# A change to a kernel

A Trainium2 kernel in raw Bass. Each change is traced through the code before it is run; then its result is given, and at the end why.

## The inputs

From the reference program:

~~~python
kernel_name = 'mk_gnn_resnorm_d4_gnn_r16_df1ee5'
~~~

The reference program's inputs, by name, type and shape:

~~~text
x: float32 [6250, 128]
src: int32 [106250]
dst: int32 [106250]
edge_attr_128: float32 [106250, 128]
edge_attr_3: float32 [106250, 3]
L0_gnn_W: float32 [128, 128]
L0_gnn_attn_l: float32 [128]
L0_gnn_attn_r: float32 [128]
L1_gnn_global_feat: float32 [1, 128]
L1_gnn_W_c: float32 [384, 128]
L1_gnn_b_c: float32 [128]
L1_gnn_W1: float32 [128, 128]
L1_gnn_b1: float32 [128]
L1_gnn_W2: float32 [128, 128]
L1_gnn_b2: float32 [128]
L1_gnn_W3: float32 [128, 128]
L1_gnn_b3: float32 [128]
L2_gnn_W1: float32 [128, 128]
L2_gnn_as1: float32 [128]
L2_gnn_ad1: float32 [128]
L2_gnn_We1: float32 [3, 128]
L2_gnn_ae1: float32 [128]
L2_gnn_b1: float32 [128]
L2_gnn_g1: float32 [128]
L2_gnn_be1: float32 [128]
L2_gnn_W2: float32 [128, 128]
L2_gnn_as2: float32 [128]
L2_gnn_ad2: float32 [128]
L2_gnn_We2: float32 [3, 128]
L2_gnn_ae2: float32 [128]
L2_gnn_b2: float32 [128]
L2_gnn_g2: float32 [128]
L2_gnn_be2: float32 [128]
L2_gnn_W3: float32 [128, 128]
L2_gnn_as3: float32 [128]
L2_gnn_ad3: float32 [128]
L2_gnn_We3: float32 [3, 128]
L2_gnn_ae3: float32 [128]
L2_gnn_b3: float32 [128]
L2_gnn_g3: float32 [128]
L2_gnn_be3: float32 [128]
L3_gnn_W1: float32 [5, 128, 128]
L3_gnn_b1: float32 [5, 128]
L3_gnn_W2: float32 [5, 128, 128]
L3_gnn_b2: float32 [5, 128]
L3_gnn_bn1_g: float32 [5, 128]
L3_gnn_bn1_b: float32 [5, 128]
L3_gnn_bn2_g: float32 [5, 128]
L3_gnn_bn2_b: float32 [5, 128]
L3_gnn_bn3_g: float32 [5, 128]
L3_gnn_bn3_b: float32 [5, 128]
~~~

## The kernel

This version passes the check below. Parts that the changes do not touch are left out, as marked.

~~~python
from contextlib import ExitStack
import concourse.bass as bass
from concourse import mybir
F32 = mybir.dt.float32
BF16 = mybir.dt.bfloat16
F16 = mybir.dt.float16
F32R = mybir.dt.float32r
I32 = mybir.dt.int32
ALU = mybir.AluOpType
ACT = mybir.ActivationFunctionType
AX = mybir.AxisListType
P = 128
N = 6250
E = 106250
D = 128
NB = -(-N // P)
GB = 5
NBP = -(-NB // (2 * GB)) * 2 * GB
NP = NBP * P
W = 4
TE = W * P
T = -(-E // TE)
TP = T + 1
U = 16
NG = 8
RT = 16
# ... lines 27 to 30 left out
K = -(-(T + NB - 1) // U) * U
KJ = -(-K // P)
KP = KJ * P
KW = KP * W
# ... lines 35 to 38 left out
PE_LAG, DVE_LAG, ACT_LAG = 7, 8, 6
# ... lines 40 to 43 left out
FIRST = 14
EARLY = 86
STORED = T // 2
RUN = 16
NV = -(-(W * T) // RUN)
NH = 3
PAIR = 2
C = D + 4
DEN, FS, MAX, ER = 0, 1, D + 1, D + 2
R = D + 1
RC = D + 2
# ... lines 55 to 61 left out
ET = W * T
DUMP = NB * P
BINS = NB + 1
HT = ET // 2
# ... lines 66 to 68 left out
RG = 4
# ... lines 70 to 74 left out
AT = -(-E // P)
# ... lines 76 to 88 left out
GROUPS = -(-NB // GS)
XE = 3
X0 = 2 * GROUPS - 2
assert X0 + -(-NB // XE) + 2 < NB
PAD_DST = NBP * P
L2VECS = ("b", "g", "be")
GVECS = ("b1", "b2", "bn1_g", "bn1_b", "bn2_g", "bn2_b", "bn3_g", "bn3_b")
def build(nc, a, out):
    ctx = ExitStack()
    with ctx:
        pe, dve, act, pool, sp = nc.tensor, nc.vector, nc.scalar, nc.gpsimd, nc.sync
        def sb(name, cols, dt=F32, parts=P):
# ... lines 101 to 107 stand in the diff
        mask_rows = dram("mask_rows", (KP + NG, P, TE), BF16)
        tail_rows = dram("tail_rows", (L1U * P, D))
        gat_rows = dram("gat_rows", (NP, RC))
        gathered = dram("gathered_0", (T // PAIR, P, PAIR * W * RC))
        sums_t = dram("sums_t", (P, NP))
        by_src = dram("by_src", (ET * P, RC))
        counts = dram("counts", ((NB + 1) * P * NWIN, WD), F16)
        adj = counts.rearrange("(i p w) c -> i p (w c)", p=P, w=NWIN)
        of_steps = dram("of_steps", (2, P, AK))
        step_rows = dram("step_rows", (2, AK), I32)
        joint = dram("joint", (1, 1))
        joint_at = dram("joint_at", (1, 1), I32)
        sorted_ids = dram("sorted_ids", (ET, 2 * P))
        X = sb("x_nodes", NBP * D)
        XTa = sb("xT_a", NP)
        XTb = sb("xT_b", NP)
        ident = sb("ident", P)
# ... lines 125 to 129 left out
        vec = sb("vectors", 128)
        aff = sb("affine", 2)
# ... lines 132 to 135 left out
        rows5 = [sb(f"rows5_{h}", GB * D) for h in range(2)]
        Wcur = sb("w_cur", D + 2)
# ... lines 138 to 140 left out
        er0 = sb("er_0", NBP)
# ... lines 142 to 145 left out
        S = gsb("state", NBP * C)
# ... lines 147 to 151 left out
        src_cols = gsb("src_cols", ET)
        dst_cols = gsb("dst_cols", ET)
        Wext = gsb("w_ext", 4 * (D + 2))
        src_idx = gsb("src_idx", ET, I32)
        extra = gsb("extra_counts", NV * NBP, F16)
        staging = gsb("gat_stage", 2 * GB * RC)
        gst = [staging[:, h * GB * RC:(h + 1) * GB * RC] for h in range(2)]
        al_cols = gsb("al_cols", 4 * KW + AHEAD * W)
        ring = gsb("ring", RT * W * RC)
# ... lines 161 to 172 left out
        PS = ctx.enter_context(nc.psum_tensor("ps", [P, 8 * 512], F32))
# ... lines 174 to 198 left out
        def end_phase(pool_dmas=()):
            for name, count in pool_dmas:
                pool.wait_ge(q[name], count)
            if pool_dmas:
                pool.dma_reset(sem_range)
            nc.all_engine_barrier(sems_to_clear=sem_range)
        def settled(eng):
            eng.sem_inc(q["open"], 1)
        class Serial:
            def __init__(self):
                self.counts = {"chain": 0, "load2": 0}
                self.last = ()
            def wait(self, eng):
                for name in self.last:
                    eng.wait_ge(q[name], self.counts[name])
            def together(self, *steps):
                for eng in {id(eng): eng for eng, *_ in steps}.values():
                    self.wait(eng)
                after = set()
                for eng, ins, *inc in steps:
                    name = "load2" if eng is pool and inc else "chain"
                    ins().then_inc(q[name], *(inc or [1]))
                    self.counts[name] += (inc or [1])[0]
                    after.add(name)
                self.last = tuple(sorted(after))
            def __call__(self, *step):
                self.together(step)
        def xb(t, c=D):
            return t[:, :].rearrange("p (b c) -> p b c", c=c)
        Xb, Sb = xb(X), xb(S, C)
        Sf = Sb[:, :, FS:FS + D]
        row = lambda v: v.rearrange("(a n) -> a n", a=1)
        col = lambda v: v.rearrange("(n a) -> n a", a=1)
        VB = {}
        def vcol(name):
            if name not in VB:
# ... lines 235 to 240 stand in the diff
                                           fill=1.0, base=0, pattern=[[-1, P]], channel_multiplier=1))
        s(pool, lambda: pool.iota(iota_p[:, :], pattern=[[0, 1]], base=0, channel_multiplier=1,
                                  allow_small_or_imprecise_dtypes=True))
# ... lines 244 to 283 stand in the diff
            load(Wst[:, i * D:(i + 1) * D], w)
        load(vcol("gf"), a["L1_gnn_global_feat"].rearrange("a n -> n a"))
        for v in ("b_c", "b1", "b2", "b3"):
            load(vcol("L1" + v), col(a["L1_gnn_" + v]))
        for l in range(3):
            for v in L2VECS:
                load(vcol(f"L2{v}{l}"), col(a[f"L2_gnn_{v}{l + 1}"]))
        g0 = len(VB)
        for l in range(GIN):
            for v in GVECS:
# ... lines 294 to 348 stand in the diff
        s(dve, lambda: dve.tensor_copy(XTb[0:1, 3072:3072 + T], firsts))
        s(dve, lambda: dve.tensor_tensor(start_row[:, 0:T], start_row[:, 0:T], XTb[0:1, 3072:3072 + T], ALU.add))
        s(dve, lambda: dve.memset(start_row[:, T:TP], float(T + NB - 1)))
# ... lines 352 to 375 stand in the diff
        s(dve, lambda: dve.tensor_copy(dlocB, dlocR))
# ... lines 377 to 395 stand in the diff
        s(dve, lambda: dve.tensor_scalar(tabR[:, 2 * KJ:3 * KJ], tcol, float(T - 1), 1.0, ALU.min, ALU.add))
        s(dve, lambda: dve.tensor_copy(tI, tcol))
        s(dve, lambda: dve.tensor_scalar(tI, tI, RT - 1, None, ALU.bitwise_and))
        s(dve, lambda: dve.tensor_copy(tabR[:, KJ:2 * KJ], tI))
        s(dve, lambda: dve.tensor_scalar(tabR[:, KJ:2 * KJ], tabR[:, KJ:2 * KJ], float(W * RC), None, ALU.mult))
        s(pe, lambda: pe.transpose(PS[0:3 * KJ, 0:P], tabR, ident[:, :]))
        s(dve, lambda: dve.tensor_copy(rows5[0][0:3 * KJ, 0:P].bitcast(I32), PS[0:3 * KJ, 0:P]))
        steptab = XTb[0:1, 0:3 * KP].bitcast(I32)
        s.together(*[(sp, lambda r=r, o=r * KP: sp.dma_start(
            steptab[:, o:o + KP].rearrange("a (j p) -> a j p", p=P),
            rows5[0][r * KJ:(r + 1) * KJ, 0:P].bitcast(I32)), 16) for r in range(3)])
        rowtab = lambda r, o, n=K: steptab[:, r * KP + o:r * KP + o + n]
        of_row = lambda t, c, i: t[:, :].rearrange("a (k c) -> a k c", c=c)[:, :, i]
        s.together((dve, lambda: dve.memset(act_tab[:, :], 0)), (dve, lambda: dve.memset(dve_tab[:, :], 0)),
                   (dve, lambda: dve.memset(pe_tab[:, :], 0)))
        s(dve, lambda: dve.memset(of_row(act_tab, 2, 1), T))
        s.together(*[(dve, lambda t=t, c=c, i=i, r=r, lead=lead: dve.tensor_copy(
            of_row(t, c, i)[:, PAD - lead:PAD - lead + K], rowtab(r, 0)))
            for t, c, wanted in ((act_tab, 2, ACT_ROWS), (dve_tab, 4, DVE_ROWS), (pe_tab, 1, PE_ROWS)) for i, (r, lead) in enumerate(wanted)])
        s(dve, lambda: dve.memset(change, 0.0))
# ... lines 416 to 423 stand in the diff
        for l in range(3):
            w0 = VB[f"We{l}0"]
            s(pe, lambda: pe.matmul(PS[:, 3 * l:3 * l + 3], vcol(f"ae{l}").to_broadcast([P, P]),
# ... lines 427 to 449 stand in the diff
            hits = [XTa[:, i * size:(i + 1) * size] for i in range(15)] + \
                [XTb[:, i * size:(i + 1) * size] for i in range(15)] + \
                [ring[:, i * size:(i + 1) * size] for i in range(20)]
            hit = [v.bitcast(BF16) for v in hits]
            assert len(hit) >= BINS
            block = al_cols[:, 0:HT].bitcast(BF16)
            strip = al_cols[:, 416:512].bitcast(BF16)
            earlier = al_cols[:, 512:576].bitcast(BF16)
            choose = al_cols[:, 576:608].bitcast(F16)
            below, lower = al_cols[:, 640:768], al_cols[:, 768:896]
            count, cum = S[:, ET:2 * ET], S[:, 5 * KW:5 * KW + ET]
# ... lines 461 to 466 left out
            def constants():
# ... lines 468 to 473 left out
                s.wait(pe)
                s.wait(dve)
            def count_bins():
# ... lines 477 to 483 left out
                m.then_inc(q["product"], 1)
# ... lines 485 to 492 left out
            def bin_starts():
                dve.wait_ge(q["product"], 1)
# ... lines 495 to 505 left out
            def rank_bins():
                s.wait(pe)
                for b in range(BINS):
                    if b >= 4:
                        pe.wait_ge(q["summed"], b - 3)
                    for h in range(2):
                        to = PS[:, b % 4 * 1024 + h * 512:b % 4 * 1024 + h * 512 + HT]
# ... lines 513 to 532 left out
        def edge_scores(s):
            def to_cols(src, dst):
                s.together(*[(pe, lambda i=i: pe.transpose(PS[:, 2048 + i * P:2048 + (i + 1) * P],
                                                           src[:, i * P:(i + 1) * P], ident[:, :]))
                             for i in range(KJ * W)])
                s(dve, lambda: dve.tensor_copy(dst.rearrange("p (j k w) -> p j w k", j=KJ, w=W),
                                               PS[:, 2048:2048 + KW].rearrange("p (j w k) -> p j w k", j=KJ, w=W)))
# ... lines 540 to 549 left out
        def extra_counts(s):
# ... lines 551 to 569 left out
            def make(v):
                if v == 0:
                    s.wait(act)
                if v >= 8:
                    act.wait_ge(q["product"], v - 7)
# ... lines 575 to 579 left out
            for r in range(NV):
                for i in range(masks_before(r), masks_before(r + 1)):
                    make_masks(i)
                dve.wait_ge(q["product"], (r + 1) * RUN)
                dve.tensor_copy(extra[:, r * NBP:(r + 1) * NBP], PS[:, r % 4 * 512:r % 4 * 512 + NBP]
                                ).then_inc(q["evac"], 1)
            for v in range(ET):
# ... lines 587 to 590 left out
                pe.matmul(PS[:, r % 4 * 512:r % 4 * 512 + NBP], one[v % 8][:, 0:P], one[v % 8][:, P:size],
                          start=v % RUN == 0, stop=v % RUN == RUN - 1).then_inc(q["product"], 1)
# ... lines 593 to 595 left out
        def masks_before(r):
            groups = ET // L1U
            return 0 if r == 0 else min(NMADE, LATE - BEGIN + (r - 1) * RUN * (groups - LATE) // ET)
        def load_numbers(i):
            b = i % MADE
            if i >= MADE:
                sp.wait_ge(q[f"st{b}"], 16 * (i // MADE))
            sp.dma_start(made[b].rearrange("p (s e) -> p s e", e=TE),
                         dloc_rows[i * MS:(i + 1) * MS, :].rearrange("(a s) e -> a s e", a=1)
                         .to_broadcast([P, MS, TE])).then_inc(q[f"dl{b}"], 16)
# ... lines 606 to 609 left out
        def store_masks(i):
            b = i % MADE
            sp.wait_ge(q["m_ready"], i + 1)
            sp.dma_start(mask_rows[i * MS:(i + 1) * MS, :, :].rearrange("s p e -> p s e"),
                         made[b].rearrange("p (s e) -> p s e", e=TE)).then_inc(q[f"st{b}"], 16)
        def sort_rows():
# ... lines 616 to 622 left out
            for g in range(n):
# ... lines 624 to 628 left out
                src = rows_of[g * L1U * P:(g + 1) * L1U * P, :] if g < n - 1 else tail_rows
                for eng in (sp, act):
                    if g >= RG:
                        eng.wait_ge(q[f"rows{b}"], 16 * L1U * (g // RG))
                sp.dma_start(buf(b)[:, :, 0:D], tiled(src)).then_inc(q[f"ld{b}"], 16)
# ... lines 634 to 637 left out
                for o, t in ((D, src_cols), (D + 1, dst_cols)):
                    act.activation(buf(b)[:, :, o], t[:, g * L1U:(g + 1) * L1U], ACT.Copy).then_inc(q["stage"], 1)
# ... lines 640 to 643 left out
                pool.wait_ge(q["stage"], 2 * (g + 1))
# ... lines 645 to 650 left out
            for b in range(MADE):
                sp.wait_ge(q[f"st{b}"], 16 * len(range(b, NMADE, MADE)))
# ... lines 653 to 718 left out
        def adjacency_steps():
# ... lines 720 to 785 left out
            full = AT // P
# ... lines 787 to 812 left out
            s.wait(sp)
# ... lines 814 to 820 left out
        def turn():
            with pe.Fori(0, HALF) as it:
                for h in range(2):
                    pe.wait_ge(q["stage"], it * 2 + h + 1)
                    pe.wait_ge(q["evac"], it * 2 + h + 1)
                    for u in range(GB):
                        pe.transpose(PS[:, h * 1024 + u * D:h * 1024 + (u + 1) * D],
                                     rows5[h][:, u * D:(u + 1) * D], ident[:, :]).then_inc(q["mm"], 1)
        def node_to_feature(t, c, dst):
            src = group_src(t, c)
            pe.sem_inc(q["mm"], 2 * GB)
            dve.sem_inc(q["evac"], 2)
            with act.Fori(0, HALF) as it:
                for h in range(2):
                    act.wait_ge(q["mm"], it * (2 * GB) + (h + 1) * GB)
                    act.activation(rows5[h][:, :].rearrange("p (b c) -> p b c", c=D), src(it * 2 + h),
                                   ACT.Copy).then_inc(q["stage"], 1)
            turn()
            with dve.Fori(0, HALF) as it:
                for h in range(2):
                    dve.wait_ge(q["mm"], it * (2 * GB) + (h + 3) * GB)
                    dve.tensor_copy(dst[:, bass.ds((it * 2 + h) * (GB * P), GB * P)],
                                    PS[:, h * 1024:h * 1024 + GB * P]).then_inc(q["evac"], 1)
            end_phase()
        def feature_to_node(src, t, c, func, scale, shift):
            pe.sem_inc(q["mm"], 2 * GB)
            dve.sem_inc(q["evac"], 2)
            with act.Fori(0, HALF) as it:
                for h in range(2):
                    act.wait_ge(q["mm"], it * (2 * GB) + (h + 1) * GB)
                    act.activation(rows5[h][:, :], src[:, bass.ds((it * 2 + h) * (GB * P), GB * P)],
                                   func, bias=shift, scale=scale).then_inc(q["stage"], 1)
            turn()
            with dve.Fori(0, HALF) as it:
                for h in range(2):
                    dve.wait_ge(q["mm"], it * (2 * GB) + (h + 3) * GB)
# ... lines 857 to 860 left out
        def linear(src, w, dst, bias, func=None, scale=None, shift=None, second=None, norm=None):
            if func is not None:
                with act.Fori(0, NCH // 2) as it:
                    for h in range(2):
                        act.wait_ge(q["mm"], it * 2 + h + 1)
                        act.activation(rows5[h][:, 0:CH], src[:, bass.ds((it * 2 + h) * CH, CH)], func,
                                       bias=shift, scale=scale).then_inc(q["stage"], 1)
# ... lines 868 to 927 left out
        def conv_out(bias, gamma, beta):
# ... lines 929 to 936 left out
            def stage(it, h):
                dve.wait_ge(q["mm"], it * (2 * GB) + (h + 1) * GB)
                settled(dve)
                dve.tensor_tensor(rows5[h][:, :].rearrange("p (b c) -> p b c", c=D), group_src(S, C)(it * 2 + h),
                                  w[:, bass.ds((it * 2 + h) * GB, GB)].rearrange("p (b a) -> p b a", a=1)
                                  .to_broadcast([P, GB, D]), ALU.mult).then_inc(q["stage"], 1)
# ... lines 943 to 967 left out
        def layer_norm():
            st = XTa[:, 0:6 * NBP]
# ... lines 970 to 1013 left out
        def project(keep):
            if keep:
                dve.memset(Sb[:, :, DEN], 1.0).then_inc(q["memset"], 1)
            W2 = D + 2
# ... lines 1018 to 1022 left out
            def stage(g, h):
                act.wait_ge(q["mm"], g + 1)
                act.activation(rows5[h][:, :], XTa[:, bass.ds(g * (GB * P), GB * P)],
                               ACT.Identity, bias=aff[:, 1:2], scale=aff[:, 0:1]).then_inc(q["stage"], 1)
            def rows_out(it, h):
                act.wait_ge(q["mm"], it * 2 + h + 3)
                act.wait_ge(q[f"st{h}"], it * 16 + 16)
                for b0, n in ((0, 3), (3, GB - 3)):
                    v = PS[:, h * 1024 + b0 // 3 * 512:h * 1024 + b0 // 3 * 512 + n * W2]
                    act.activation(gst[h][:, b0 * RC:(b0 + n) * RC].rearrange("p (b c) -> p b c", c=RC)[:, :, 1:RC],
                                   v.rearrange("p (b c) -> p b c", c=W2)[:, :, 0:R], ACT.Copy
                                   ).then_inc(q["out"], 1)
# ... lines 1035 to 1053 left out
            with dve.Fori(0, HALF) as it:
                for h in range(2):
                    dve.wait_ge(q["out"], (it * 2 + h) * 2 + 6)
                    for b0, n in ((0, 3), (3, GB - 3)):
                        o = h * 1024 + b0 // 3 * 512
                        v = PS[:, o:o + n * W2].rearrange("p (b c) -> p b c", c=W2)
                        st = S[:, bass.ds((it * 2 + h) * (GB * C) + b0 * C, n * C)] \
                            .rearrange("p (b c) -> p b c", c=C)
                        if keep:
                            dve.tensor_copy(st[:, :, FS:FS + D], v[:, :, 0:D])
                            dve.tensor_scalar(st[:, :, MAX:MAX + 1], v[:, :, D:D + 1], cur[:, 3:4], None, ALU.add)
                            to = st[:, :, ER:ER + 1]
                        else:
                            to = er0[:, b0:][:, bass.ds((it * 2 + h) * GB, n)].rearrange("p (b a) -> p b a", a=1)
                        last = dve.tensor_copy(to, v[:, :, D + 1:D + 2])
# ... lines 1069 to 1082 left out
        def counts_of(eng, regs):
            to = count_regs[eng.engine][0:len(regs)]
# ... lines 1085 to 1127 left out
        def gather_first_layer(begin, end):
            first, pairs = begin // PAIR, (end - begin) // PAIR
# ... lines 1130 to 1144 left out
            def load(it, g):
                sp.dma_start(ring[:, g * W * RC:(g + 1) * W * RC],
                             gathered[bass.ds(it * (RT // PAIR // 2) + g // PAIR // 2, 1), :,
                                      g % PAIR * W * RC:(g % PAIR + 1) * W * RC].rearrange("a p c -> (a p) c")
                             ).then_inc(q[f"rows{g}"], 16)
# ... lines 1150 to 1190 left out
        NODE, COL, BLOCK = range(3, 6)
        LIMIT = {BC: (0, NB * C), SLOT: (0, (RT - 1) * W * RC), NEED: (1, T), NODE: (0, NB * P), COL: (0, ET - W),
                 BLOCK: (FS, NB * C + FS)}
        def pipeline(eng, body, lag, table, rows, every, first=None, U=U, K=K):
# ... lines 1195 to 1220 left out
        def gat_edges(al0, streamed=False, turn=None):
# ... lines 1222 to 1280 left out
            def pe_body(n, u, have, look):
# ... lines 1282 to 1289 left out
                if have(7):
# ... lines 1291 to 1297 left out
                    m.then_inc(q["product"], 1)
# ... lines 1299 to 1317 left out
            def dve_body(n, u, have, look):
                m = sm[u % 8]
                if have(0):
# ... lines 1321 to 1325 left out
                    dve.tensor_tensor_reduce(out=m[:, 0:TE], in0=spread(u)[:, 0:TE],
                                             in1=mask[g], scale=1.0,
                                             scalar=m[:, TE + 1:TE + 2], op0=ALU.add, op1=ALU.min,
                                             accum_out=m[:, TE:TE + 1]).then_inc(q["masked"], 1)
                if have(8):
                    v = (u - 8) % U
                    st = S[:, bass.ds(look(BC, -DVE_LAG), R)]
                    dve.wait_ge(q["product"], n - 7)
# ... lines 1334 to 1354 left out
            def act_body(n, u, have, look):
# ... lines 1356 to 1367 left out
                if have(6):
                    v = (u - 6) % U
                    act.wait_ge(q["transposed"], n - 5)
                    if have(10):
                        act.wait_ge(q["product"], n - 9)
                    act.activation(pw[v % 4], bank(BP + v % 2, TE), ACT.Copy).then_inc(q["pw_ready"], 1)
# ... lines 1374 to 1396 left out
            if not streamed:
                for i in range(2 * STREAMS):
                    act.wait_ge(q[f"st{i}"], 16 * K // 2)
# ... lines 1400 to 1402 left out
        def source_sums():
            dve.memset(S[:, :], 0.0).then_inc(q["memset"], 1)
# ... lines 1405 to 1412 left out
            def load(g, h, done=None):
                if done is not None:
                    sp.wait_ge(q["product"], done)
                    sp.wait_ge(q["stage"], g * 2 - 6)
                sp.dma_start(ring[:, h * group:(h + 1) * group].rearrange("p (t c) -> p t c", c=RC),
                             by_src[bass.ds(g * (RG * TE), RG * TE), :].rearrange("(t p) c -> p t c", p=P)
                             ).then_inc(q[f"ld{h}"], 16)
            for h in range(RG):
                load(h, h)
            loads, pairs = T // RG, (EARLY - FIRST) // PAIR
# ... lines 1423 to 1431 left out
            with act.Fori(0, T // RT) as it:
                for h in range(RG):
                    act.wait_ge(q[f"ld{h}"], it * 16 + 16)
                    v = ring[:, h * group:(h + 1) * group].rearrange("p (t c) -> p t c", c=RC)
                    for o, to in ((D, src_cols), (D + 1, dst_cols)):
                        act.activation(to[:, bass.ds((it * RG + h) * (RG * W), RG * W)], v[:, :, o], ACT.Copy
                                       ).then_inc(q["stage"], 1)
            def pe_body(n, u, have, look):
# ... lines 1440 to 1445 left out
                m.then_inc(q["product"], 1)
            def dve_body(n, u, have, look):
                if have(0):
                    dve.wait_ge(q["stage"], look(NEED, 0))
                    if have(4):
                        dve.wait_ge(q["product"], n - 3)
# ... lines 1452 to 1456 left out
                if have(2):
                    v = (u - 2) % SU
                    st = S[:, bass.ds(look(BLOCK, -2), D)]
                    dve.wait_ge(q["product"], n - 1)
                    if have(3):
                        dve.wait_ge(q["summed"], n - 2)
                    dve.tensor_tensor(st, st, bank(v % 4, D), ALU.add).then_inc(q["summed"], 1)
# ... lines 1464 to 1467 left out
        def second_layer(l, following):
# ... lines 1469 to 1476 left out
            def rectify(w):
                if w >= 2:
                    act.wait_ge(q["mm"], w - 1)
                act.activation(rows5[w % 2][:, 0:width_of(w)], XTa[:, w * WD:w * WD + width_of(w)], ACT.Relu,
                               bias=aff[:, 1:2], scale=aff[:, 0:1]).then_inc(q["stage"], 1)
# ... lines 1482 to 1493 left out
            def pe_program():
                for w in range(NWIN):
                    pe.wait_ge(q["stage"], w + 1)
# ... lines 1497 to 1501 left out
            def dve_program():
                for w in range(NWIN):
                    dve.wait_ge(q["mm"], w + 1)
                    settled(dve)
                    dve.bn_stats(stat[:, w * 6:w * 6 + 6], bank(w % 4, min(WD, N - w * WD))).then_inc(q["stats"], 1)
# ... lines 1507 to 1514 left out
        def aggregate(l, first):
# ... lines 1516 to 1525 left out
            def sp_program():
                sp.dma_start(wst(7), a["L3_gnn_W2"][bass.ds(l, 1), :, :].rearrange("a i o -> (a i) o")
                             ).then_inc(q["load"], 16)
                for n in range(2 * NB):
                    k, i = divmod(n, NB)
                    before = n - len(part0) if k == 0 else n - len(part1) if i >= len(part1) else NB - 1
                    if n == NB:
                        sp.wait_ge(q["stage"], GROUPS)
# ... lines 1534 to 1536 left out
                    c0, c1 = edges[k]
                    sp.dma_start(tile_at(n), adj[i, :, c0:c1]).then_inc(q[sem_at(n)], 16)
                sp.wait_ge(q["load"], 16)
            def pieces(n, begin, end):
                k, i = divmod(n, NB)
                c0, c1 = edges[k]
# ... lines 1543 to 1546 left out
            def ready(eng, n):
                eng.wait_ge(q[sem_at(n)], 16 * use_at(n))
                if n >= 2:
                    eng.wait_ge(q["product"], n - 1)
            def dve_widen(n):
                k, i = divmod(n, NB)
                c0, c1 = edges[k]
# ... lines 1554 to 1563 left out
            def act_widen(n):
                k, i = divmod(n, NB)
                c0, c1 = edges[k]
# ... lines 1567 to 1571 left out
            def rectify(g):
# ... lines 1573 to 1575 left out
                act.activation(rows5[g % 2][:, 0:n], XTb[:, g * GS * P:g * GS * P + n], ACT.Copy if first else ACT.Relu,
                               **({} if first else dict(bias=aff[:, 1:2], scale=aff[:, 0:1]))).then_inc(q["stage"], 1)
# ... lines 1578 to 1580 left out
            def high(g):
                act.wait_ge(q["mm"], g + 1)
                act.activation(of(g, 0), space(g).rearrange("p (b c) -> p b c", c=D), ACT.Copy).then_inc(q["act_a"], 1)
# ... lines 1584 to 1648 left out
            def turn_group(g):
                pe.wait_ge(q["stage"], g + 1)
                if g >= 2:
                    pe.wait_ge(q["evac"], g - 1)
                for j in range(len(blocks_of(g))):
                    m = pe.matmul(space(g)[:, j * D:(j + 1) * D], rows5[g % 2][:, j * P:(j + 1) * P], wst(6),
                                  start=True, stop=True)
                m.then_inc(q["mm"], 1)
# ... lines 1657 to 1663 left out
            def product(n):
# ... lines 1665 to 1677 left out
                m.then_inc(q["product"], 1)
            def pe_program():
                turn_group(0)
                turn_group(1)
                for n in range(2 * NB):
# ... lines 1683 to 1688 left out
                    if n == NB - 1:
                        s.wait(pe)
                    if n % NB == NB - 1:
                        for w in parts[n // NB]:
                            for x in range(3):
                                m = pe.matmul(bank_of(w), V3[0:NV, x * D:(x + 1) * D],
                                              run_hit[0:NV, w * WD:w * WD + width_of(w)], start=False, stop=x == 2)
                            m.then_inc(q["summed"], 1)
            sp_program()
            act_program()
            dve_program()
# ... lines 1700 to 1712 stand in the diff
        adjacency_steps()
        node_to_feature(S, C, XTb)
        s = Serial()
        s.together((sp, lambda: sp.dma_start(sums_t[:, :], XTb[:, :]), 16), (dve, lambda: dve.memset(S[:, :], 0.0)))
        s.together((dve, lambda: dve.memset(Sb[:, :, MAX], EMPTY)),
                   (dve, lambda: dve.tensor_copy(Sb[:, :, ER], er0[:, :])))
        s.wait(dve)
        end_phase()
        gat_edges(0, streamed=True)
        def divide_state():
            s = Serial()
# ... lines 1724 to 1736 left out
        def softplus_layer(src, w, dst, bias, tmp):
# ... lines 1738 to 1741 left out
            with pe.Fori(0, NCH // 2) as it:
                for h in range(2):
                    pe.wait_ge(q["evac"], it * 2 + h + 1)
                    pe.matmul(bank(h, CH), w, chunk(src, it * 2 + h), start=True, stop=True).then_inc(q["mm"], 1)
            def read(i, h):
                dve.wait_ge(q["mm"], i + 3)
                dve.tensor_scalar(chunk(dst, i), bank(h, CH), bias, None, ALU.add).then_inc(q["evac"], 1)
            def minus_abs(i):
                dve.wait_ge(q["evac"], i + 3)
                dve.scalar_tensor_tensor(chunk(tmp, i), chunk(dst, i), -1.0, chunk(dst, i), ALU.mult, ALU.min
                                         ).then_inc(q["stage"], 1)
# ... lines 1753 to 1761 left out
            for i, v in enumerate(parts):
                act.wait_ge(q["stage"], (i + 1) * NCH // 4)
# ... lines 1764 to 1771 left out
        linear(XTa, wst(0), S, c1, second=(XTb, wst(1)))
# ... lines 1773 to 1800 left out
        s.wait(sp)
# ... lines 1802 to 1806 left out
        s.wait(sp)
# ... lines 1808 to 1834 left out
        s.wait(sp)
# ... lines 1836 to 1847 left out
        S = sb("last_state", NBP * C)
# ... lines 1849 to 1852 left out
        sp.dma_start(out[0:full * P, :].rearrange("(b p) f -> p b f", p=P), Xb[:, 0:full, :]).then_inc(q["out"], 16)
        sp.dma_start(out[full * P:N, :], Xb[0:N - full * P, full, :]).then_inc(q["out"], 16)
# ... lines 1855 to 1874 left out
~~~

## The check

Each version is built for the chip and then run in the instruction-level simulator with its race detector on. The run must end, and the outputs must be finite and agree with the reference within bounds. A version can fail by a data race, a semaphore race, a deadlock, NaN or inf, wrong values, a read of memory that it has not written, or a refusal by the build. The simulator fills memory that was never written with NaN and refuses most reads of bytes that still belong to an earlier tile.

## Change 1, to the kernel above

~~~diff
--- before.py
+++ after.py
@@ -101,7 +101,6 @@
             return ctx.enter_context(nc.sbuf_tensor(name, [parts, cols], dt))
         def dram(name, shape, dt=F32):
             return nc.dram_tensor(name, shape, dt).ap()
-        src_pad = dram("src_pad", (TP, TE), I32)
         dst_pad = dram("dst_pad", (TP, TE), I32)
         ea3_pad = dram("ea3_pad", (TP, TE * 3))
         dloc_rows = dram("dloc_rows", (KP + NG, TE), BF16)
@@ -235,6 +234,7 @@
                 VB[name] = len(VB)
             return vec[:, VB[name]:VB[name] + 1]
         s = Serial()
+        dve.memset(vec[:, :], 0.0).then_inc(q["memset"], 1)
         s(pool, lambda: pool.memset(ones[:, :], 1.0))
         s(pool, lambda: pool.memset(ident[:, :], 0.0))
         s(pool, lambda: pool.affine_select(out=ident[:, :], in_=ident[:, :], compare_op=ALU.not_equal,
@@ -244,40 +244,72 @@
         s(pool, lambda: pool.iota(iota_row[:, :], pattern=[[1, P]], base=0, channel_multiplier=0,
                                   allow_small_or_imprecise_dtypes=True))
         s(dve, lambda: dve.tensor_copy(ident_b[:, :], ident[:, :]))
-        s(dve, lambda: dve.memset(XTa[:, :], 0.0))
+        zero_rows = ring[:, RT * W * RC - D:RT * W * RC]
+        s(dve, lambda: dve.memset(zero_rows, 0.0))
+        s(dve, lambda: dve.memset(XTa[0:1, 0:3 * (TE * TP - E)], 0.0))
         s(dve, lambda: dve.memset(X[:, (NB - 1) * D:], 0.0))
-        s(dve, lambda: dve.memset(vec[:, :], 0.0))
+        s(dve, lambda: dve.memset(S[:, 0:KW].bitcast(I32), DUMP))
+        s(dve, lambda: dve.memset(S[:, 5 * KW:6 * KW].bitcast(I32), PAD_DST))
         s(dve, lambda: dve.memset(small[:, :], 0.0))
         for h in range(2):
             s(dve, lambda: dve.memset(gst[h], 1.0))
         pad_i = XTb[0:1, 0:TE * TP - E].bitcast(I32)
-        dump_i = XTb[0:1, 2048:2048 + TE * TP - E].bitcast(I32)
-        s(dve, lambda: dve.memset(dump_i, DUMP))
         s(dve, lambda: dve.memset(pad_i, PAD_DST))
         flat = lambda t: t.rearrange("t e -> (t e)")
-        zeros = XTa[:, 0:D]
-        loads = []
+        others = []
         def load(dst, src):
-            loads.append((dst, src))
+            others.append((dst, src))
         full = N // P
-        load(Xb[:, 0:full, :], a["x"][0:full * P, :].rearrange("(b p) f -> p b f", p=P))
-        load(Xb[0:N - full * P, full, :], a["x"][full * P:N, :])
-        for pad, name, fill in ((src_pad, "src", dump_i), (dst_pad, "dst", pad_i)):
-            load(flat(pad)[0:E].rearrange("(p c) -> p c", p=125), a[name].rearrange("(p c) -> p c", p=125))
-            load(row(flat(pad)[E:]), fill)
-        load(flat(ea3_pad)[0:3 * E].rearrange("(p c) -> p c", p=125),
-             a["edge_attr_3"].rearrange("(p c) k -> p (c k)", p=125))
-        n_pad = 3 * (TE * TP - E)
-        load(row(flat(ea3_pad)[3 * E:]), XTa[0:1, 0:n_pad])
+        W2 = D + 2
+        XC = NBP // GB
+        run_i = XTb[0:NV, 2047:2048].bitcast(I32)
+        firsts = XTb[0:1, 1024:1024 + T].bitcast(I32)
+        srcR = S[:, 0:KW].bitcast(I32)
+        dstT = S[:, 5 * KW:6 * KW].bitcast(I32)
+        whole_tiles = E // TE
+        score_cols = [vcol(f"{x}{l}") for l in range(4) for x in ("as", "ad")]
+        score_vecs = [a[n] for n in ("L0_gnn_attn_l", "L0_gnn_attn_r", *[f"L2_gnn_{x}{l}" for l in (1, 2, 3)
+                                                                         for x in ("as", "ad")])]
+        gat_w = [a["L0_gnn_W"]] + [a[f"L2_gnn_W{l}"] for l in (1, 2, 3)]
+        left = T * TE - E
+        with nc.allow_non_contiguous_dma(reason="vectors laid along partitions"):
+            sp.dma_start(firsts, row(a["dst"][0:1 + (T - 1) * TE:TE])).then_inc(q["ld0"], 16)
+            sp.dma_start(run_i, col(a["dst"][0:E:RUN * P])).then_inc(q["ld0"], 16)
+            sp.dma_start(flat(dst_pad)[0:E].rearrange("(p c) -> p c", p=125),
+                         a["dst"].rearrange("(p c) -> p c", p=125)).then_inc(q["ld1"], 16)
+            sp.dma_start(flat(ea3_pad)[0:3 * E].rearrange("(p c) -> p c", p=125),
+                         a["edge_attr_3"].rearrange("(p c) k -> p (c k)", p=125)).then_inc(q["ld1"], 16)
+            for l in range(4):
+                act.dma_start(Wext[:, l * W2:l * W2 + D], gat_w[l]).then_inc(q["ld3"], 16)
+            for to, v in zip(score_cols, score_vecs):
+                act.wait_ge(q["memset"], 1)
+                act.dma_start(to, col(v)).then_inc(q["ld3"], 16)
+            for g in range(NB // XC):
+                act.dma_start(Xb[:, g * XC:(g + 1) * XC, :],
+                              a["x"][g * XC * P:(g + 1) * XC * P, :].rearrange("(b p) f -> p b f", p=P)
+                              ).then_inc(q[f"got{g}"], 16)
+            act.dma_start(Xb[:, NB // XC * XC:full, :],
+                          a["x"][NB // XC * XC * P:full * P, :].rearrange("(b p) f -> p b f", p=P)
+                          ).then_inc(q[f"got{NB // XC}"], 16)
+            s.wait(act)
+            act.dma_start(Xb[0:N - full * P, full, :], a["x"][full * P:N, :]).then_inc(q[f"got{NB // XC}"], 16)
+            s.wait(sp)
+            sp.dma_start(row(flat(dst_pad)[E:]), pad_i).then_inc(q["ld1"], 16)
+            sp.dma_start(row(flat(ea3_pad)[3 * E:]), XTa[0:1, 0:3 * (TE * TP - E)]).then_inc(q["ld1"], 16)
+            for to, name in ((srcR, "src"), (dstT, "dst")):
+                sp.dma_start(to[:, 0:TE], a[name][0:P * TE].rearrange("(p e) -> p e", e=TE)).then_inc(q["ld2"], 16)
+                sp.dma_start(to[0:whole_tiles - P, TE:2 * TE],
+                             a[name][P * TE:whole_tiles * TE].rearrange("(p e) -> p e", e=TE)).then_inc(q["ld2"], 16)
+                sp.dma_start(to[whole_tiles - P:whole_tiles - P + 1, TE:TE + E - whole_tiles * TE],
+                             row(a[name][whole_tiles * TE:E])).then_inc(q["ld2"], 16)
+            ea_all = ring[0:125, 2 * GB * P:2 * GB * P + 3 * E // 125]
+            sp.dma_start(ea_all, a["edge_attr_3"].rearrange("(p c) k -> p (c k)", p=125)).then_inc(q["ld4"], 16)
         tail0 = (ET // L1U - 1) * L1U * P
         load(tail_rows[0:E - tail0, :], a["edge_attr_128"][tail0:E, :])
         left = L1U * P - (E - tail0)
         for r in range(0, left, P):
             n = min(P, left - r)
-            load(tail_rows[E - tail0 + r:E - tail0 + r + n, :], XTa[0:n, 0:D])
-        gat_w = [a["L0_gnn_W"]] + [a[f"L2_gnn_W{l}"] for l in (1, 2, 3)]
-        for l in range(4):
-            load(Wext[:, l * (D + 2):l * (D + 2) + D], gat_w[l])
+            load(tail_rows[E - tail0 + r:E - tail0 + r + n, :], zero_rows[0:n, :])
         l1w = [a["L1_gnn_W_c"][0:D, :], a["L1_gnn_W_c"][D:2 * D, :], a["L1_gnn_W_c"][2 * D:3 * D, :],
                a["L1_gnn_W1"], a["L1_gnn_W2"], a["L1_gnn_W3"]]
         for i, w in enumerate(l1w):
@@ -294,55 +326,122 @@
                 vcol(f"G{v}{l}")
         for i, v in enumerate(GVECS):
             load(vec[:, g0 + i:g0 + GIN * len(GVECS):len(GVECS)], a["L3_gnn_" + v].rearrange("l n -> n l"))
-        for l, (n1, n2) in enumerate([("L0_gnn_attn_l", "L0_gnn_attn_r")] +
-                                     [(f"L2_gnn_as{l}", f"L2_gnn_ad{l}") for l in (1, 2, 3)]):
-            load(vcol(f"as{l}"), col(a[n1]))
-            load(vcol(f"ad{l}"), col(a[n2]))
         for l in range(3):
             load(vcol(f"ae{l}"), col(a[f"L2_gnn_ae{l + 1}"]))
             w0 = len(VB)
             for c in range(3):
                 vcol(f"We{l}{c}")
             load(vec[:, w0:w0 + 3], a[f"L2_gnn_We{l + 1}"].rearrange("c n -> n c"))
-        for eng in (sp, act):
-            s.wait(eng)
         with nc.allow_non_contiguous_dma(reason="vectors laid along partitions"):
-            for i, (dst, src) in enumerate(loads):
-                (sp, act)[i % 2].dma_start(dst, src).then_inc(q["load"], 16)
-            run_i = XTb[0:NV, 2047:2048].bitcast(I32)
-            sp.dma_start(run_i, col(a["dst"][0:E:RUN * P])).then_inc(q["load"], 16)
-            firsts = XTb[0:1, 1024:1024 + T].bitcast(I32)
-            sp.dma_start(firsts, row(a["dst"][0:1 + (T - 1) * TE:TE])).then_inc(q["load"], 16)
-        for eng in (pe, dve, act, pool, sp):
-            eng.wait_ge(q["load"], 16 * (len(loads) + 2))
-        end_phase()
+            for dst, src in others:
+                sp.dma_start(dst, src).then_inc(q["load"], 16)
+        def project_first(s):
+            turned = [ring[:, h * GB * P:(h + 1) * GB * P] for h in range(2)]
+            n = NBP // GB
+            s.wait(pe)
+            s.wait(act)
+            def turn_group(g):
+                pe.wait_ge(q[f"got{min(g * GB // XC, NB // XC)}"], 32 if g * GB // XC == NB // XC else 16)
+                if g >= 1:
+                    pe.wait_ge(q["stage"], 2 * g)
+                for u in range(GB):
+                    m = pe.transpose(PS[:, 6 * 512 + u * P:6 * 512 + (u + 1) * P], Xb[:, g * GB + u, :], ident[:, :])
+                m.then_inc(q["transposed"], 1)
+            def multiply(g):
+                pe.wait_ge(q["stage"], 2 * g + 2)
+                if g >= 1:
+                    pe.wait_ge(q["out"], 4 * g)
+                for u in range(GB):
+                    o = 512 + u // 3 * 512 + u % 3 * W2
+                    m = pe.matmul(PS[:, o:o + W2], turned[g % 2][:, u * P:(u + 1) * P], Wext[:, 0:W2], start=True,
+                                  stop=True)
+                m.then_inc(q["product"], 1)
+            def stage(g):
+                act.wait_ge(q["transposed"], g + 1)
+                if g >= 2:
+                    act.wait_ge(q["product"], g - 1)
+                for c0, c1 in ((0, 512), (512, GB * P)):
+                    act.activation(turned[g % 2][:, c0:c1], PS[:, 6 * 512 + c0:6 * 512 + c1], ACT.Copy
+                                   ).then_inc(q["stage"], 1)
+            def rows_out(g):
+                act.wait_ge(q["product"], g + 1)
+                if g >= 2:
+                    act.wait_ge(q[f"st{g % 2}"], 16 * (g // 2))
+                for b0, m in ((0, 3), (3, GB - 3)):
+                    v = PS[:, 512 + b0 // 3 * 512:512 + b0 // 3 * 512 + m * W2].rearrange("p (b c) -> p b c", c=W2)
+                    act.activation(gst[g % 2][:, b0 * RC:(b0 + m) * RC].rearrange("p (b c) -> p b c", c=RC)[:, :, 1:RC],
+                                   v[:, :, 0:R], ACT.Copy).then_inc(q["out"], 1)
+                    act.activation(er0[:, g * GB + b0:g * GB + b0 + m].rearrange("p (b a) -> p b a", a=1),
+                                   v[:, :, D + 1:W2], ACT.Copy).then_inc(q["out"], 1)
+            def store(g):
+                act.wait_ge(q["out"], 4 * g + 4)
+                act.dma_start(gat_rows[g * GB * P:(g + 1) * GB * P, :].rearrange("(b p) f -> p b f", p=P),
+                              gst[g % 2].rearrange("p (b c) -> p b c", c=RC)).then_inc(q[f"st{g % 2}"], 16)
+            def groups(first, last):
+                for g in range(first, last):
+                    multiply(g)
+                    if g + 1 < n:
+                        turn_group(g + 1)
+            turn_group(0)
+            for g in range(n):
+                stage(g)
+                if g:
+                    rows_out(g - 1)
+                    store(g - 1)
+            rows_out(n - 1)
+            store(n - 1)
+            return groups
         start_row = XTb[0:1, 2048:2048 + TP]
         kcol = small[:, 0:KJ]
         tcol = small[:, 8:8 + KJ]
         bcol = small[:, 16:16 + KJ]
         b128 = small[:, 24:24 + KJ]
         tcol_i = step_idx[:, :]
-        srcR = S[:, 0:KW].bitcast(I32)
         dstR = S[:, KW:2 * KW].bitcast(I32)
         eaR = S[:, 2 * KW:5 * KW]
         tabR = small[:, 32:32 + 3 * KJ]
         tI = small[:, 48:48 + KJ].bitcast(I32)
-        ea_all = XTb[0:125, 3584:3584 + 3 * E // 125]
         dlocR = XTa[:, 0:KW]
         srcF = XTa[:, KW:2 * KW]
         alR = XTa[:, 2 * KW:3 * KW]
-        dstT = S[:, 5 * KW:6 * KW].bitcast(I32)
         dlocB = XTa[:, 3 * KW:4 * KW].bitcast(BF16)[:, 0:KW]
         BC, SLOT, NEED = range(3)
         PE_ROWS = [(SLOT, -PE_LAG)]
         DVE_ROWS = [(SLOT, AHEAD), (BC, 1), (BC, -DVE_LAG)]
         ACT_ROWS = [(BC, 0), (NEED, AHEAD)]
         change = XTb[0:1, 3072:3072 + KP]
-        s = Serial()
         s(pool, lambda: pool.iota(kcol, pattern=[[P, KJ]], base=0, channel_multiplier=1,
                                   allow_small_or_imprecise_dtypes=True))
         s(pool, lambda: pool.iota(start_row, pattern=[[1, TP]], base=0, channel_multiplier=0,
                                   allow_small_or_imprecise_dtypes=True))
+        def to_cols(src, dst):
+            s.together(*[(pe, lambda i=i: pe.transpose(PS[:, 2048 + i * P:2048 + (i + 1) * P],
+                                                       src[:, i * P:(i + 1) * P], ident[:, :]))
+                         for i in range(KJ * W)])
+            s(dve, lambda: dve.tensor_copy(dst.rearrange("p (j k w) -> p j w k", j=KJ, w=W),
+                                           PS[:, 2048:2048 + KW].rearrange("p (j w k) -> p j w k", j=KJ, w=W)))
+        pe.wait_ge(q["ld3"], 16 * 12)
+        s.together(*[(pe, lambda l=l: pe.transpose(PS[:, (12 + l) * D:(13 + l) * D], Wext[:, l * W2:l * W2 + D],
+                                                   ident[:, :])) for l in range(4)])
+        s(dve, lambda: dve.tensor_copy(rows5[0][:, 0:4 * D], PS[:, 12 * D:16 * D]))
+        s.together(*[(pe, lambda l=l, v0=VB[f"as{l}"]: pe.matmul(PS[:, 1536 + 2 * l:1536 + 2 * l + 2],
+                                                                 rows5[0][:, l * D:(l + 1) * D], vec[:, v0:v0 + 2],
+                                                                 start=True, stop=True)) for l in range(4)])
+        dve.wait_ge(q["ld3"], 16 * 12)
+        s(dve, lambda: dve.tensor_scalar(xb(Wext, W2)[:, :, D:W2], PS[:, 1536:1544].rearrange("p (l c) -> p l c", c=2),
+                                         -1.0, None, ALU.mult))
+        project_groups = project_first(s)
+        dve.wait_ge(q["ld2"], 96)
+        s(dve, lambda: dve.tensor_copy(srcF, srcR))
+        to_cols(srcF, alR)
+        project_groups(0, 1)
+        s.together((dve, lambda: dve.tensor_copy(src_cols[:, :], alR[:, 0:ET])),
+                   (dve, lambda: dve.tensor_copy(src_idx[:, :], alR[:, 0:ET])),
+                   (dve, lambda: dve.tensor_copy(dlocR, dstT)))
+        to_cols(dlocR, alR)
+        project_groups(1, 2)
+        s(dve, lambda: dve.tensor_copy(dst_cols[:, :], alR[:, 0:ET]))
+        dve.wait_ge(q["ld0"], 32)
         s(dve, lambda: dve.tensor_scalar(firsts, firsts, 7, None, ALU.logical_shift_right))
         s(dve, lambda: dve.memset(firsts[:, 0:1], 0))
         s(dve, lambda: dve.tensor_copy(run_dst[0:NV, :], run_i))
@@ -352,24 +451,19 @@
         for o in range(0, TP, 512):
             n = min(512, TP - o)
             s(pe, lambda: pe.matmul(PS[:, o:o + n], ones[0:1, :], start_row[:, o:o + n], start=True, stop=True))
+        project_groups(2, 8)
         s.together(*[(dve, lambda j=j: dve.tensor_scalar(XTb[:, 4096 + j * 512:4096 + j * 512 + TP], PS[:, 0:TP],
                                                          kcol[:, j:j + 1], 0.0, ALU.is_le, ALU.add,
                                                          accum_out=tcol[:, j:j + 1])) for j in range(KJ)])
         s(dve, lambda: dve.tensor_scalar(tcol, tcol, 1.0, None, ALU.subtract))
         s(dve, lambda: dve.tensor_tensor(bcol, kcol, tcol, ALU.subtract))
         s(dve, lambda: dve.tensor_scalar(b128, bcol, float(P), None, ALU.mult))
-        s.together((dve, lambda: dve.tensor_copy(tcol_i, tcol)), (dve, lambda: dve.memset(S[:, 0:KW], 0.0)),
-                   (dve, lambda: dve.memset(S[:, 5 * KW:6 * KW], 0.0)))
+        s(dve, lambda: dve.tensor_copy(tcol_i, tcol))
         def by_step(j, dst, tab, w):
             return pool, lambda: pool.indirect_dma_start(dst[:, j * w:(j + 1) * w], None, tab[:, :],
                                                          bass.IndirectOffsetOnAxis(tcol_i[:, j:j + 1], 0)), 16
-        def by_tile(j, to, pad):
-            n = min(P, T - j * P)
-            return sp, lambda: sp.dma_start(to[0:n, j * TE:(j + 1) * TE], pad[j * P:j * P + n, :]), 16
-        s.together(*[by_step(j, *x) for j in range(KJ) for x in ((dstR, dst_pad, TE), (eaR, ea3_pad, 3 * TE))],
-                   *[by_tile(j, *x) for j in range(-(-T // P)) for x in ((srcR, src_pad), (dstT, dst_pad))],
-                   (act, lambda: act.dma_start(ea_all, a["edge_attr_3"].rearrange("(p c) k -> p (c k)", p=125)), 16))
-        s(dve, lambda: dve.tensor_copy(srcF, srcR))
+        pool.wait_ge(q["ld1"], 64)
+        s.together(*[by_step(j, *x) for j in range(KJ) for x in ((dstR, dst_pad, TE), (eaR, ea3_pad, 3 * TE))])
         s(dve, lambda: dve.tensor_copy(dlocR, dstR))
         s.together(*[(dve, lambda j=j, v=dlocR[:, j * TE:(j + 1) * TE]: dve.tensor_scalar(
             v, v, b128[:, j:j + 1], None, ALU.subtract)) for j in range(KJ)])
@@ -377,19 +471,7 @@
         s.together((sp, lambda: sp.dma_start(dloc_rows[0:KP, :].rearrange("(j p) e -> p j e", p=P),
                                              dlocB.rearrange("p (j e) -> p j e", e=TE)), 16),
                    (sp, lambda: sp.dma_start(dloc_rows[KP:KP + NG, :], dlocB[0:NG, 0:TE]), 16))
-        def to_cols(src, dst):
-            s.together(*[(pe, lambda i=i: pe.transpose(PS[:, 2048 + i * P:2048 + (i + 1) * P],
-                                                       src[:, i * P:(i + 1) * P], ident[:, :]))
-                         for i in range(KJ * W)])
-            s(dve, lambda: dve.tensor_copy(dst.rearrange("p (j k w) -> p j w k", j=KJ, w=W),
-                                           PS[:, 2048:2048 + KW].rearrange("p (j w k) -> p j w k", j=KJ, w=W)))
-        to_cols(srcF, alR)
-        s(dve, lambda: dve.tensor_copy(src_cols[:, :], alR[:, 0:ET]))
-        s(dve, lambda: dve.tensor_copy(src_idx[:, :], alR[:, 0:ET]))
-        s(dve, lambda: dve.tensor_copy(dlocR, dstT))
-        to_cols(dlocR, alR)
-        s(dve, lambda: dve.tensor_copy(dst_cols[:, :], alR[:, 0:ET]))
-        again = XTa[:, 0:ET - RUN]
+        again = XTa[:, KW:KW + ET - RUN]
         s(dve, lambda: dve.tensor_tensor(again, alR[:, RUN:ET], alR[:, 0:ET - RUN], ALU.is_equal))
         s(dve, lambda: dve.scalar_tensor_tensor(dst_cols[:, RUN:], again, 0.25, dst_cols[:, RUN:], ALU.mult, ALU.add))
         s(dve, lambda: dve.tensor_scalar(tabR[:, 0:KJ], bcol, float(C), None, ALU.mult))
@@ -416,8 +498,11 @@
         s(dve, lambda: dve.tensor_tensor(change[:, 0:K - 1], rowtab(BC, 1, K - 1), rowtab(BC, 0, K - 1), ALU.subtract))
         s(dve, lambda: dve.tensor_scalar(change, change, MASKED / C, None, ALU.mult))
         s(pe, lambda: pe.matmul(PS[:, 0:KP], ones[0:1, :], change, start=True, stop=True))
+        project_groups(8, NBP // GB)
         s(dve, lambda: dve.tensor_copy(fresh[:, :], PS[:, 0:KP]))
         s(dve, lambda: dve.tensor_copy(freetab[:, :], start_row[:, TG:T + 1:TG]))
+        for eng in (pe, dve):
+            eng.wait_ge(q["load"], 16 * len(others))
         vl = small[:, 32:41]
         eam = small[:, 41:44]
         tmp3 = small[:, 48:51]
@@ -427,23 +512,20 @@
                                     vec[:, w0:w0 + 3], start=True, stop=True))
         s(dve, lambda: dve.tensor_scalar(vl, PS[:, 0:9], -1.0, None, ALU.mult))
         s(dve, lambda: dve.memset(al_cols[:, 4 * KW:], 0.0))
+        dve.wait_ge(q["ld4"], 16)
         s(dve, lambda: dve.tensor_reduce(tmp3[0:125, :], ea_all.rearrange("p (n c) -> p c n", c=3), AX.X, ALU.add))
         s(pe, lambda: pe.matmul(PS[:, 0:3], ones[0:125, :], tmp3[0:125, :], start=True, stop=True))
         s(dve, lambda: dve.tensor_scalar(eam, PS[:, 0:3], 1.0 / E, None, ALU.mult))
         for l in range(3):
             s(dve, lambda: dve.tensor_tensor(tmp3, eam, vl[:, 3 * l:3 * l + 3], ALU.mult))
             s(dve, lambda: dve.tensor_reduce(aloop[:, l:l + 1], tmp3, AX.X, ALU.add))
-        s.together(*[(pe, lambda l=l: pe.transpose(PS[:, l * D:(l + 1) * D], Wext[:, l * (D + 2):l * (D + 2) + D],
-                                                   ident[:, :])) for l in range(4)])
-        s(dve, lambda: dve.tensor_copy(rows5[0][:, 0:4 * D], PS[:, 0:4 * D]))
-        s.together(*[(pe, lambda l=l, v0=VB[f"as{l}"]: pe.matmul(PS[:, 2 * l:2 * l + 2], rows5[0][:, l * D:(l + 1) * D],
-                                                                 vec[:, v0:v0 + 2], start=True, stop=True))
-                     for l in range(4)])
-        s(dve, lambda: dve.tensor_scalar(xb(Wext, D + 2)[:, :, D:D + 2], PS[:, 0:8].rearrange("p (l c) -> p l c", c=2),
-                                         -1.0, None, ALU.mult))
         c1 = vcol("c1")
         s(pe, lambda: pe.matmul(PS[:, 0:1], Wst[:, 2 * D:3 * D], vcol("gf"), start=True, stop=True))
         s(dve, lambda: dve.tensor_tensor(c1, PS[:, 0:1], vcol("L1b_c"), ALU.add))
+        for h in range(2):
+            act.wait_ge(q[f"st{h}"], 16 * (NBP // GB // 2))
+        s(dve, lambda: dve.memset(aff[:, 0:1], 1.0))
+        s(dve, lambda: dve.memset(aff[:, 1:2], 0.0))
         end_phase([("load2", s.counts["load2"])])
         def positions():
             size = HT
@@ -1700,13 +1782,6 @@
             pe_program()
             norm_affine(gv["bn1_g"], gv["bn1_b"], NWIN, s)
             end_phase()
-        s = Serial()
-        s(dve, lambda: dve.memset(aff[:, 0:1], 1.0))
-        s(dve, lambda: dve.memset(aff[:, 1:2], 0.0))
-        s(dve, lambda: dve.tensor_copy(Wcur[:, :], Wext[:, 0:D + 2]))
-        end_phase()
-        node_to_feature(X, D, XTa)
-        project(False)
         positions()
         sort_rows()
         source_sums()
~~~

### Trace

1. Hunks in order.
 - `src_pad` is dropped from DRAM.
 - `vec` memset moves first and increments `memset`. The full XTa memset shrinks to `XTa[0:1, 0:3 * (TE * TP - E)]`, and `zero_rows` is placed at the end of `ring`. S[:, 0:KW] and S[:, 5*KW:6*KW] are filled with DUMP and PAD_DST.
 - Loads are split over ld0 (2), ld1 (4), ld2 (6), ld3 (12), ld4 (1), got0..got4 and `load`.
 - `project_first` replaces `node_to_feature(X, D, XTa)` and `project(False)`. It uses ring 0:1280, PSUM banks 1, 2, 6, 7 and semaphores transposed, product, stage, out, st0, st1.
 - `to_cols` and the score columns of Wext move earlier. `ea_all` moves to ring, and `again` moves to XTa from KW.
 - The end waits for st0 and st1, sets `aff`, and keeps a single `end_phase`.

2. Numbers: NB=49, NBP=50, T=208, TP=209, ET=832, K=KP=256, KJ=2, KW=1024, RC=130, W2=130, XC=10, full=48. TE*TP-E = 107008-106250 = 758, so the edge padding source is XTa[0, 0:2274].

3. Are the direct tile loads right? whole_tiles=207. `to[:, 0:TE]` takes tiles 0..127, the second DMA takes 79 rows (tiles 128..206), and the third takes 106250-105984 = 266 elements on partition 79. The rest keeps DUMP or PAD_DST, the old padding. Six DMAs give 96, which is what `dve.wait_ge(q["ld2"], 96)` asks for. They are issued after `s.wait(sp)`, so the fills precede them.

4. Do the x groups arrive before use? got0..got3 receive 16 each for blocks 0:40. got4 receives 16 for 40:48 and 16 for the 106 rows of block 48. `turn_group` uses g*5//10: g=0 waits got0 at 16, g=5 waits got2, and g=9 waits got4 at 32. The last DMA follows `s.wait(act)`, after the memset of X from block 48. Block 49 is zero from that memset.

5. Scores: the twelve ld3 DMAs total 192. The vector loads follow `act.wait_ge(q["memset"], 1)`. `score_cols` allocates as0, ad0, as1, ad1 in turn, so `vec[:, v0:v0 + 2]` is the pair. Both pe and dve wait for 192. The negated products go to Wext columns 128:130, and `s.wait(pe)` in `project_first` orders them before the first multiply.

6. PSUM: the turned blocks occupy 3072..3712 (banks 6 and 7), and the products 512..902 and 1024..1284 (banks 1 and 2). The serial chain uses bank 0, bank 3 (1536..2048) and banks 4 and 5 (`to_cols`). Same-bank pairs inside the projection: `turn_group(1)` waits stage 2, meaning both copies of group 0 are done. `multiply(1)` waits out 4, the four reads of group 0. For g=9 these are stage 18 and out 36. The disjoint banks and these waits close the collision question.

7. Can pe and act block each other? Act runs stage(0), stage(1), rows_out(0). Pe runs turn 0, multiply(0), turn 1. stage(1) needs transposed 2, given by `project_groups(0, 1)` after stage 2. stage(2) needs transposed 3 and product 1. Its transposed count comes from groups(1,2), whose multiply(1) needs stage 4 and out 4, both earlier in act's list. At the end, groups(8,10) finishes product 10 and act drains. No cycle appears.

8. Stores: `rows_out(g)` waits st at 16*(g//2), so g=2 waits st0 at 16 and g=9 waits st1 at 64. Five stores on each reach 80, and the closing wait is 16*5. Column 0 of each gst row is the 1.0 memset. Columns 1..129 come from product columns 0..128, and er0 takes column 129, as in `project(False)`.

9. Ring regions: turned 0:1280, `ea_all` 1280:3830, zero_rows 8192:8320. They are disjoint. `ea_all` is read after `dve.wait_ge(q["ld4"], 16)`. For XTb, pad_i is 0:758, firsts 1024:1232, run_i column 2047 and start_row 2048:2257, also disjoint. ld0 is waited at 32 before firsts is shifted.

10. Who holds XTa now? The padding DMA is `sp.dma_start(row(flat(ea3_pad)[3 * E:]), XTa[0:1, 0:3 * (TE * TP - E)]).then_inc(q["ld1"], 16)`. It reads partition 0, columns 0:2274. Next, dve runs `dve.wait_ge(q["ld2"], 96)` and `tensor_copy(srcF, srcR)`, with srcF = XTa[:, 1024:2048]. Partition 0, columns 1024..2047, overlaps the DMA source. Is there an ld1 wait before that write? The only one is `pool.wait_ge(q["ld1"], 64)`, placed much later, before `by_step`. The chain waits of dve at that point cover pool, pe and dve steps, none of which waited for ld1.

11. Does ld2 imply ld1? All these DMAs leave from sp, the padding one earlier. That is issue order. The Trainium skill's DMA page says completion is not FIFO per issuing engine, since DMAs may run on different numbers of engines. A later descriptor shows an earlier read finished only within one queue of one SDMA engine, and nothing orders DMAs across the 16. A one-partition padding row and 128- or 79-row tile loads split differently, so six complete ld2 transfers do not cover the padding read.

12. The overlap repeats. `to_cols(srcF, alR)` writes XTa 2048:3072, meeting 2048..2273. `tensor_copy(dlocR, dstT)` writes XTa 0:1024, also before pool's ld1 wait. Formerly every engine waited for the whole `load` count before any of these writes. In the changed text that edge is gone for dve.

13. What about pad_i? XTb 0:758 is next overwritten by the steptab DMA, a chain step after `by_step`, which ran behind pool's ld1 wait. That one is ordered. ea3_pad and dst_pad themselves are read after ld1 = 64 (four DMAs), also ordered. `zero_rows` and the `load` DMAs are waited by pe and dve at 16*len(others) before the barrier.

14. Value effect: the overwritten source would reach only the padded edges' attributes, and in a timed run the short padding DMA would normally finish first. Numbers would thus likely stay right, and the complaint would come from the race detector. The definitions of q and its names (ld4, got0..got4) are in left-out lines and cannot be judged.

15. Weighing: projection, PSUM and counts hold. The one open place is the write-after-read on XTa partition 0 between the ea3_pad padding DMA (ld1) and dve's srcF copy behind ld2 only. The forecast is a data race there, with the doubt that the detector may order DMAs of one issuing queue.

Verdict before the run: it fails with a data race (chance of passing: 36 in 100).

### Result

The version passed the check.

## Why change 1 passed

A near version failed with a semaphore race:

~~~text
SemaphoreRace: DVE (I-64) waits for semaphore $100 chain >= 6, which can be met by Pool (I-159) (incremented it to 6) and also by DVE (I-62) (incremented it to 8): on hardware the wait may pass after either.
~~~

From that version to this one (the hunks that bear on the fault; 7 others are left out):

~~~diff
--- before.py
+++ after.py
@@ -409,5 +411,4 @@
         ACT_ROWS = [(BC, 0), (NEED, AHEAD)]
         change = XTb[0:1, 3072:3072 + KP]
-        s = Serial()
         s(pool, lambda: pool.iota(kcol, pattern=[[P, KJ]], base=0, channel_multiplier=1,
                                   allow_small_or_imprecise_dtypes=True))
~~~

The place that could most easily have broken is the chain counter. The change removes the `end_phase()` after the loads, whose `nc.all_engine_barrier(sems_to_clear=sem_range)` had protected the second `s = Serial()` in the passing kernel. A new Serial starts with `{"chain": 0, "load2": 0}` and `self.last = ()`. This version deletes that second `s = Serial()`, so the `kcol` iota waits for the earlier chain and counts continue.

The near version keeps it, with no clear before it. Counting the printed steps: five Pool steps (ones, two for ident, two iotas) bring `chain` to 5. The restarted `kcol` iota waits for nothing and brings it to 6. The `start_row` iota waits only for 1 and brings it to 7. The `ident_b` copy on DVE brings it to 8. The `zero_rows` memset then waits for 6, which was meant to say that `ident_b` is done. This matches the message: Pool to 6, DVE to 8, wait `>= 6`. The ids are likely those instructions. The deciding rule, that an increment which a wait did not count, and which can meet the wait in place of a counted one, must be ordered after the wait or after the increments that it counted, fits the message; the counts come from the code.

The `XTa` reuse behind `ld2` also holds, as explained below.

On a chip. No chip run of this version is shown, and a pass in the simulator leaves that open.

The trace in hindsight. Step 11 went wrong: "six complete ld2 transfers do not cover the padding read". It assumed that different splits leave some engine uncovered. The padding DMA and `sp.dma_start(to[:, 0:TE], ...)` share the sync queue, the latter issued later. By the Trainium skill's DMA page, a slowest dimension of 128 on both sides gives k = 16, so the later load runs on every engine that the padding can use. On one queue of one engine, a completed later descriptor means that the earlier one has finished reading. With `dve.wait_ge(q["ld2"], 96)`, the full total, all 16 engines are past the padding read. The hazard is a write after a read, so finished reading is enough. The data race forecast in step 15 falls with it. The overlaps and the missing `ld1` wait that steps 10 and 12 read off the code are real, but by that rule they are no fault.

No step visited the deleted `s = Serial()` together with the deleted `end_phase()`. The `Serial` class and the two deletions show the risk. The projection counts in steps 6 to 8 recount correctly.

To carry over. When a change removes a barrier that clears semaphores, check that each counter object created after it is removed too, or that its counts continue. For a DMA source overwritten behind a later DMA's full semaphore, check the queue and whether the later DMA covers all engines of the earlier one, since this orders its reads.
